# SP main loop rolled up per pair of batches, with residual-row traffic moved to the ScalarE queue and the ScalarE loop rotated

A Trainium2 kernel in raw Bass, reviewed for correctness before it was run.

## The reference

~~~python
import numpy as np
import jax
import jax.numpy as jnp
def _softmax(x, axis=-1):
    return jax.nn.softmax(x, axis=axis)
def _gelu(x):
    return jax.nn.gelu(x, approximate=True)
def _silu(x):
    return jax.nn.silu(x)
def _sigmoid(x):
    return jax.nn.sigmoid(x)
def _layernorm(x, axis=-1, eps=1e-05):
    m = jnp.mean(x, axis=axis, keepdims=True)
    v = jnp.var(x, axis=axis, keepdims=True)
    return (x - m) / jnp.sqrt(v + eps)
def _scatter_add(tgt, idx, src, axis=0):
    return tgt.at[idx].add(src)
def _segment_sum(src, seg, n):
    return jax.ops.segment_sum(src, seg, n)
kernel_name = 'mk_cond_resid_d4_seqx_r8_33adcc'
def setup_inputs(seed: int=0):
    np.random.seed(seed)
    _w = jnp.asarray
    def _rec_inputs():
        import jax
        import jax.numpy as jnp
        _rk = jax.random.key(seed)
        x = -7.109e-05 + 0.9999 * jax.random.normal(jax.random.fold_in(_rk, 1), (64, 32, 512), jnp.float32)
        _lenS = 32 - jax.random.randint(jax.random.fold_in(_rk, 7), (64,), 0, max(1, 32 // 4) + 1, jnp.int32)
        _lenS2 = 32 - jax.random.randint(jax.random.fold_in(_rk, 8), (64,), 0, max(1, 32 // 4) + 1, jnp.int32)
        itok_B_0_15 = jax.random.randint(jax.random.fold_in(_rk, 11), (64,), 0, 16, jnp.int32)
        itok_B_6_15 = jax.random.randint(jax.random.fold_in(_rk, 12), (64,), 6, 16, jnp.int32)
        itok_Bx16_0_63 = jax.random.randint(jax.random.fold_in(_rk, 13), (64, 16), 0, 64, jnp.int32)
        itok_B_207_1644 = jax.random.randint(jax.random.fold_in(_rk, 14), (64,), 207, 1645, jnp.int32)
        return (x, itok_B_0_15, itok_B_6_15, itok_Bx16_0_63, itok_B_207_1644)
    x, itok_B_0_15, itok_B_6_15, itok_Bx16_0_63, itok_B_207_1644 = _rec_inputs()
    def _L0_cond_setup():
        import jax, jax.numpy as jnp
        import numpy as np
        B, C, T = (64, 32, 512)
        S, D = (16, 32)
        key = jax.random.key(seed)
        k1, k2, k3 = jax.random.split(key, 3)
        x = jax.random.normal(k1, (B, C, T), dtype=jnp.float32)
        condition = jax.random.randint(k2, (B,), 0, S, dtype=jnp.int64)
        bound = float(np.sqrt(6.0 / C))
        weights = jax.random.uniform(k3, (S, C, D), dtype=jnp.float32, minval=-bound, maxval=bound)
        return {'x': x, 'condition': condition, 'weights': weights}
    _L0_cond_all = _L0_cond_setup()
    _L0_cond_in = {k: v for k, v in _L0_cond_all.items() if k in ('weights',)}
    del _L0_cond_all
    def _L1_cond_setup():
        import jax, jax.numpy as jnp
        import numpy as np
        B, S, D_IN, D_OUT = (4, 256, 512, 512)
        RANK, MAX_LORAS = (16, 32)
        key = jax.random.key(seed)
        ks = jax.random.split(key, 6)
        x = jax.random.normal(ks[0], (B, S, D_IN), dtype=jnp.float32)
        adapter_ids = jax.random.randint(ks[1], (B,), 0, MAX_LORAS)
        base_weight = jax.random.normal(ks[2], (D_OUT, D_IN), dtype=jnp.float32) * D_IN ** (-0.5)
        base_bias = jax.random.normal(ks[3], (D_OUT,), dtype=jnp.float32) * 0.01
        lora_A_w = jax.random.normal(ks[4], (MAX_LORAS, RANK, D_IN), dtype=jnp.float32) * D_IN ** (-0.5)
        lora_B_w = jax.random.normal(ks[5], (MAX_LORAS, D_OUT, RANK), dtype=jnp.float32) * RANK ** (-0.5)
        return {'x': x, 'adapter_ids': adapter_ids, 'base_weight': base_weight, 'base_bias': base_bias, 'lora_A_w': lora_A_w, 'lora_B_w': lora_B_w}
    _L1_cond_all = _L1_cond_setup()
    _L1_cond_in = {k: v for k, v in _L1_cond_all.items() if k in ('base_weight', 'base_bias', 'lora_A_w', 'lora_B_w')}
    del _L1_cond_all
    def _L2_cond_setup():
        import jax, jax.numpy as jnp
        import numpy as np
        B, S, HID = (4, 128, 512)
        D, HQ, HK = (128, 32, 8)
        PAGES, PSIZE, NPP = (64, 32, 16)
        THETA = 10000.0
        EPS = 1e-06
        SCALE = 1.0 / float(np.sqrt(D))
        def _rmsnorm(t, w):
            var = jnp.mean(t * t, axis=-1, keepdims=True)
            return t * jax.lax.rsqrt(var + EPS) * w
        def _rope(t, pos):
            inv_freq = 1.0 / THETA ** (jnp.arange(0, D, 2, dtype=jnp.float32) / D)
            freqs = pos[..., None].astype(jnp.float32) * inv_freq
            cos = jnp.cos(freqs)[:, :, None, :]
            sin = jnp.sin(freqs)[:, :, None, :]
            t1, t2 = (t[..., :D // 2], t[..., D // 2:])
            return jnp.concatenate([t1 * cos - t2 * sin, t2 * cos + t1 * sin], axis=-1)
        key = jax.random.key(seed)
        ks = jax.random.split(key, 10)
        x = jax.random.normal(ks[0], (B, S, HID), jnp.float32)
        Wq = jax.random.normal(ks[1], (HQ * D, HID), jnp.float32) * 0.02
        Wk = jax.random.normal(ks[2], (HK * D, HID), jnp.float32) * 0.02
        Wv = jax.random.normal(ks[3], (HK * D, HID), jnp.float32) * 0.02
        Wo = jax.random.normal(ks[4], (HID, HQ * D), jnp.float32) * 0.02
        q_norm_w = jax.random.uniform(ks[5], (D,), jnp.float32)
        k_norm_w = jax.random.uniform(ks[6], (D,), jnp.float32)
        k_cache = jax.random.normal(ks[7], (PAGES, PSIZE, HK, D), jnp.float32)
        v_cache = jax.random.normal(ks[8], (PAGES, PSIZE, HK, D), jnp.float32)
        block_table = jnp.arange(B * NPP, dtype=jnp.int32).reshape(B, NPP)
        cache_seqlens = jax.random.randint(ks[9], (B,), 0, 475).astype(jnp.int32)
        return dict(x=x, Wq=Wq, Wk=Wk, Wv=Wv, Wo=Wo, q_norm_w=q_norm_w, k_norm_w=k_norm_w, k_cache=k_cache, v_cache=v_cache, block_table=block_table, cache_seqlens=cache_seqlens)
    _L2_cond_all = _L2_cond_setup()
    _L2_cond_in = {k: v for k, v in _L2_cond_all.items() if k in ('Wq', 'Wk', 'Wv', 'Wo', 'q_norm_w', 'k_norm_w', 'k_cache', 'v_cache')}
    del _L2_cond_all
    def _L3_cond_setup():
        import jax, jax.numpy as jnp
        import numpy as np
        NUM_CONDITIONS = 16
        IN_CH = 32
        OUT_CH = 32
        B = 64
        T = 512
        key = jax.random.key(seed)
        k_x, k_w, k_c = jax.random.split(key, 3)
        x = jax.random.normal(k_x, (B, IN_CH, T), dtype=jnp.float32)
        bound = float(np.sqrt(6.0 / IN_CH))
        weights = jax.random.uniform(k_w, (NUM_CONDITIONS, IN_CH, OUT_CH), dtype=jnp.float32, minval=-bound, maxval=bound)
        condition = jax.random.randint(k_c, (B,), 0, NUM_CONDITIONS, dtype=jnp.int64)
        return {'x': x, 'weights': weights, 'condition': condition}
    _L3_cond_all = _L3_cond_setup()
    _L3_cond_in = {k: v for k, v in _L3_cond_all.items() if k in ('weights',)}
    del _L3_cond_all
    return {'x': x, 'itok_B_0_15': itok_B_0_15, 'itok_B_6_15': itok_B_6_15, 'itok_Bx16_0_63': itok_Bx16_0_63, 'itok_B_207_1644': itok_B_207_1644, 'L0_cond_weights': _L0_cond_in['weights'], 'L1_cond_base_weight': _L1_cond_in['base_weight'], 'L1_cond_base_bias': _L1_cond_in['base_bias'], 'L1_cond_lora_A_w': _L1_cond_in['lora_A_w'], 'L1_cond_lora_B_w': _L1_cond_in['lora_B_w'], 'L2_cond_Wq': _L2_cond_in['Wq'], 'L2_cond_Wk': _L2_cond_in['Wk'], 'L2_cond_Wv': _L2_cond_in['Wv'], 'L2_cond_Wo': _L2_cond_in['Wo'], 'L2_cond_q_norm_w': _L2_cond_in['q_norm_w'], 'L2_cond_k_norm_w': _L2_cond_in['k_norm_w'], 'L2_cond_k_cache': _L2_cond_in['k_cache'], 'L2_cond_v_cache': _L2_cond_in['v_cache'], 'L3_cond_weights': _L3_cond_in['weights']}
def reference(x, itok_B_0_15, itok_B_6_15, itok_Bx16_0_63, itok_B_207_1644, L0_cond_weights, L1_cond_base_weight, L1_cond_base_bias, L1_cond_lora_A_w, L1_cond_lora_B_w, L2_cond_Wq, L2_cond_Wk, L2_cond_Wv, L2_cond_Wo, L2_cond_q_norm_w, L2_cond_k_norm_w, L2_cond_k_cache, L2_cond_v_cache, L3_cond_weights):
    import jax
    import jax.numpy as jnp
    def _L0_cond_ref(x, condition, weights):
        import jax, jax.numpy as jnp
        import numpy as np
        B, C, T = (64, 32, 512)
        S, D = (16, 32)
        W = weights[condition]
        return jnp.einsum('bct,bcd->bdt', x, W)
    def _L1_cond_ref(x, adapter_ids, base_weight, base_bias, lora_A_w, lora_B_w):
        import jax, jax.numpy as jnp
        import numpy as np
        B, S, D_IN, D_OUT = (4, 256, 512, 512)
        RANK, MAX_LORAS = (16, 32)
        result = jnp.einsum('bsd,od->bso', x, base_weight) + base_bias
        A = lora_A_w[adapter_ids]
        Bw = lora_B_w[adapter_ids]
        h = jnp.einsum('bsd,brd->bsr', x, A)
        lora_out = jnp.einsum('bsr,bor->bso', h, Bw)
        result = result + lora_out
        return result.astype(x.dtype)
    def _L2_cond_ref(x, Wq, Wk, Wv, Wo, q_norm_w, k_norm_w, k_cache, v_cache, block_table, cache_seqlens):
        import jax, jax.numpy as jnp
        import numpy as np
        B, S, HID = (4, 128, 512)
        D, HQ, HK = (128, 32, 8)
        PAGES, PSIZE, NPP = (64, 32, 16)
        THETA = 10000.0
        EPS = 1e-06
        SCALE = 1.0 / float(np.sqrt(D))
        def _rmsnorm(t, w):
            var = jnp.mean(t * t, axis=-1, keepdims=True)
            return t * jax.lax.rsqrt(var + EPS) * w
        def _rope(t, pos):
            inv_freq = 1.0 / THETA ** (jnp.arange(0, D, 2, dtype=jnp.float32) / D)
            freqs = pos[..., None].astype(jnp.float32) * inv_freq
            cos = jnp.cos(freqs)[:, :, None, :]
            sin = jnp.sin(freqs)[:, :, None, :]
            t1, t2 = (t[..., :D // 2], t[..., D // 2:])
            return jnp.concatenate([t1 * cos - t2 * sin, t2 * cos + t1 * sin], axis=-1)
        bsz, seqlen, _ = x.shape
        q = jnp.einsum('bsd,ed->bse', x, Wq).reshape(bsz, seqlen, HQ, D)
        k = jnp.einsum('bsd,ed->bse', x, Wk).reshape(bsz, seqlen, HK, D)
        v = jnp.einsum('bsd,ed->bse', x, Wv).reshape(bsz, seqlen, HK, D)
        q = _rmsnorm(q, q_norm_w)
        k = _rmsnorm(k, k_norm_w)
        pos = cache_seqlens[:, None] + jnp.arange(seqlen)[None, :]
        q = _rope(q, pos)
        k = _rope(k, pos)
        L = NPP * PSIZE
        kc = k_cache[block_table].reshape(bsz, L, HK, D)
        vc = v_cache[block_table].reshape(bsz, L, HK, D)
        k_all = jnp.concatenate([kc, k], axis=1)
        v_all = jnp.concatenate([vc, v], axis=1)
        valid_c = jnp.arange(L)[None, :] < cache_seqlens[:, None]
        valid = jnp.concatenate([valid_c, jnp.ones((bsz, seqlen), dtype=bool)], axis=1)
        rep = HQ // HK
        k_all = jnp.repeat(k_all, rep, axis=2)
        v_all = jnp.repeat(v_all, rep, axis=2)
        scores = jnp.einsum('bqhd,bkhd->bhqk', q, k_all) * SCALE
        scores = jnp.where(valid[:, None, None, :], scores, -1e+30)
        probs = jax.nn.softmax(scores, axis=-1)
        o = jnp.einsum('bhqk,bkhd->bqhd', probs, v_all)
        o = o.reshape(bsz, seqlen, HQ * D)
        return jnp.einsum('bse,de->bsd', o, Wo)
    def _L3_cond_ref(x, weights, condition):
        import jax, jax.numpy as jnp
        import numpy as np
        NUM_CONDITIONS = 16
        IN_CH = 32
        OUT_CH = 32
        B = 64
        T = 512
        W = weights[condition]
        return jnp.einsum('bct,bcd->bdt', x, W)
    x = x + _L0_cond_ref(x, itok_B_0_15, L0_cond_weights)
    x = x + _L1_cond_ref(x, itok_B_6_15, L1_cond_base_weight, L1_cond_base_bias, L1_cond_lora_A_w, L1_cond_lora_B_w)
    x = x + _L2_cond_ref(x, L2_cond_Wq, L2_cond_Wk, L2_cond_Wv, L2_cond_Wo, L2_cond_q_norm_w, L2_cond_k_norm_w, L2_cond_k_cache, L2_cond_v_cache, itok_Bx16_0_63, itok_B_207_1644)
    x = x + _L3_cond_ref(x, L3_cond_weights, itok_B_0_15)
    return x
_drawn_inputs = setup_inputs
def setup_inputs(seed=0):
    import zlib
    import numpy as np
    out = dict(_drawn_inputs(seed))
    spreads = {}
    factors = {'L1_cond_base_bias': 8.0,
     'L2_cond_Wq': 4.15,
     'L2_cond_Wk': 8.0,
     'L2_cond_Wv': 8.0,
     'L2_cond_q_norm_w': 7.211,
     'L2_cond_k_norm_w': 8.0,
     'L2_cond_k_cache': 4.24}
    for name, (base, spread) in spreads.items():
        noise = np.random.default_rng([zlib.crc32(name.encode()), seed]).standard_normal(out[name].shape)
        drawn = base * np.exp(spread * noise) if base else spread * noise
        out[name] = jnp.asarray(drawn.astype(out[name].dtype))
    for name, factor in factors.items():
        out[name] = (out[name] * factor).astype(out[name].dtype)
    return out
~~~

## The kernel before

This version passed the check below.

Parts that the change does not touch are left out, as marked.

~~~python
from contextlib import ExitStack
import concourse.bass as bass
import numpy as np
from concourse import mybir
F32 = mybir.dt.float32
F32R = mybir.dt.float32r
I32 = mybir.dt.int32
ALU = mybir.AluOpType
ACT = mybir.ActivationFunctionType
B, C, T = 64, 32, 512
D, HQ, HK = 128, 32, 8
REP = HQ // HK
PAGES, PSIZE, NPP = 64, 32, 16
L = NPP * PSIZE
RANK, LORAS = 16, 32
CONDS = 16
P = 128
BT = P // C
NT = B // BT
HC = T // P
KW = (NPP + 1) * PSIZE
HW = 4 * P
QKB = HQ // 4 + HK // 4
VB = HK // 4
UG = BT * HK
NU = B * HK
SPLIT_AT = 5
SPLIT_LAG = 4
FIRST_AT = {8: 0, 13: 1}
LAG = 3
ROT = 24
H2 = HQ // 2
WO_AT = {u: 1 if u in (7, 8, 15, 16, 23, 24, 30, 31) else 2 for u in range(4, UG)}
WO_FROM, at = {}, 0
for u in WO_AT:
    WO_FROM[u], at = at, at + WO_AT[u]
assert at == 3 * H2
HEADS_AT = {2: (1, 3, 0), 5: (1, 0, 1), 6: (1, 1, 1), 8: (1, 2, 1), 10: (1, 3, 1), 18: (0, 0, 0), 21: (0, 1, 0), 26: (0, 2, 0)}
RESIDUAL = UG - 1
TURN = 6
WO_SPLIT = 8
SCALE = 1.0 / float(np.sqrt(D))
EPS = 1e-6
NEG = -1e30
TWO_PI = 2.0 * np.pi
C1 = 6.28125
C2 = float(np.float32(1.93500518798828125e-3))
C3 = float(np.float32(TWO_PI - 6.28125 - 1.93500518798828125e-3))
ROUND = 1.5 * 2.0 ** 23
PI_IN = float(np.nextafter(np.float32(np.pi), np.float32(0)))
def ge(eng, sem, val):
    if not isinstance(val, int) or val > 0:
        eng.wait_ge(sem, val)
def build(nc, x, cond_row, id_row, bt_row, idx_pages, seq_tok, seq_all, w0, w3, wb, bias,
          lora_a, lora_b, wqk, wv, wo, qn, kn, kT_cache, v_cache, ident_c, eye_c, iota_c, row_c, invf_c,
          hmask_c, out):
    ctx = ExitStack()
    with ctx:
        def sb(name, shape, dt=F32):
            return ctx.enter_context(nc.sbuf_tensor(name, shape, dt))
        def rounded(name, region_at, offset, n):
            return nc.alloc_sbuf_tensor_at(name, [P, n], F32R, offset=region_at + 4 * offset)
        def sem(name):
            return ctx.enter_context(nc.semaphore(name))
        qkT_d = nc.dram_tensor("qkT_d", (B, D, QKB, P), F32, kind="Internal").ap()
        v_d = nc.dram_tensor("v_d", (REP, NT * P, VB, D), F32, kind="Internal").ap()
        oT_d = nc.dram_tensor("oT_d", (NT, D, BT, T), F32, kind="Internal").ap()
        x2_d = nc.dram_tensor("x2_d", (NT, P, T), F32, kind="Internal").ap()
        atA = -(-nc.sbuf_base // 32) * 32
        regA = sb("regA", [P, HQ * T])
        x2T_hi, x2T_lo = (rounded(f"x2T_{part}", atA, i * HC * NT * P, HC * NT * P)[:, :].rearrange("p (c n) -> p c n", c=HC)
                          for i, part in enumerate(("hi", "lo")))
        WSZ = H2 * T
        wo_hi, wo_lo = (rounded(f"wo_{part}", atA, i * WSZ, WSZ)[:, :] for i, part in enumerate(("hi", "lo")))
        wo_raw = regA[:, WSZ:2 * WSZ]
        KSZ, VSZ, OSZ = (NPP + 1) * HK * PSIZE, 4 * HK * D, VB * D
        KV = KSZ + VSZ + OSZ
        atK = -(-nc.sbuf_base // 32) * 32
        regK = sb("regK", [P, 2 * KV])
        k_sb = [regK[:, i * KV:i * KV + KSZ].rearrange("p (s h t) -> p s h t", s=NPP + 1, h=HK) for i in range(2)]
        v_sb = [regK[:, i * KV + KSZ:i * KV + KSZ + VSZ].rearrange("p (k n) -> p k n", k=4) for i in range(2)]
        vo_sb = [regK[:, i * KV + KSZ + VSZ:(i + 1) * KV] for i in range(2)]
        wo3_raw = regK[:, 0:WSZ]
        wo3_lo = rounded("wo3_lo", atK, 0, WSZ)[:, :]
        o3_raw = [regK[:, KV + i * H2 * P:KV + (i + 1) * H2 * P] for i in range(2)]
        o3_parts = [rounded(f"o3_{part}", atK, KV + (2 + i) * H2 * P, H2 * P)[:, :] for i, part in enumerate(("hi", "lo"))]
        tabs = regK[:, KV:KV + 4 * NT * D].rearrange("p (k t d) -> p k t d", k=4, t=NT)
# ... lines 88 to 103 left out
        la_sb = inK(LORAS * HC * RANK).rearrange("p (k n) -> p k n", k=LORAS)
        ids = inK(B)[0:1, :].bitcast(I32)
        CSZ = 12 * T + 7 * KW + 2 * HW + 2 * H2 * P + 4 * T + 3 * P
        atC = -(-nc.sbuf_base // 32) * 32
        regC = sb("regC", [P, CSZ])
        at[0] = 0
        def inC(n):
# ... lines 111 to 131 left out
        hmask = qr_sb[0][0:BT * RANK, 2 * P:3 * P]
        invf, seqi = qr_sb[0][:, 3 * P:3 * P + D // 2], qr_sb[0][:, 3 * P + D // 2:4 * P].bitcast(I32)
        idxi = qr_sb[1][:, 0:B * 4].bitcast(I32)
        at[0] = 0
        q_sb = [inC(HK * P) for _ in range(2)]
        w3_sb = q_sb[0][:, 0:CONDS * C].rearrange("p (k d) -> p k d", k=CONDS)
        o_st = inC(T)
        x2r = inC(T)
        pT_sb = [inC(L) for _ in range(2)]
        q_hi, q_lo = [parts("q_hi0", HW)], [parts("q_lo0", HW)]
# ... lines 142 to 158 left out
        o3_hi, o3_lo = ((y, x) for x, y in zip((oT_hi, oT_lo), o3_parts))
        xy = [o_st, x2r]
        mask = sb("mask", [P, KW])
        ident = sb("ident", [P, P])
        iota = sb("iota", [P, L])
        rowc = sb("rowc", [P, 1])
        seqt = sb("seqt", [P, NT], I32)
        pos = sb("pos", [P, NT])
        seqf = sb("seqf", [P, B])
        HD = D // 2
        ang, turns, red = (regK[:, KV + (i + 4) * NT * HD:KV + (i + 5) * NT * HD] for i in range(3))
        idx_all = sb("idx_all", [P, (B + 1) * 4], I32)
        idx = [sb(f"idx{i}", [P, 4], I32) for i in range(4)]
        cond = sb("cond", [1, B], I32)
        btab = sb("btab", [1, BT * NPP], I32)
        btab0 = sb("btab0", [1, 2 * NPP], I32)
        bd3 = [pT_sb[i][:, 0:P] for i in range(2)]
        ss = sb("ss", [P, 4, 4])
        sd = sb("sd", [P, 4, 4])
        rstd = sb("rstd", [P, 4, 4])
        epsc = sb("epsc", [P, 1])
        nmx = sb("nmx", [P, 4])
        rs = sb("rs", [P, 4])
        rinv = sb("rinv", [P, 4])
        warm = sb("warm", [P, 2])
        hold = sb("hold", [P, 4])
        S = ctx.enter_context(nc.psum_tensor("S", [P, 1024], F32))
        oP = ctx.enter_context(nc.psum_tensor("oP", [P, 2048], F32))
        bank2 = [ctx.enter_context(nc.psum_tensor(f"bank{i}", [P, 512], F32)) for i in range(6, 8)]
# ... lines 188 to 209 left out
        s_x2lo = sem("s_x2lo")
        s_khi, s_klo = sem("s_khi"), sem("s_klo")
        s_vp, s_vc = sem("s_vp"), sem("s_vc")
        s_vst = [sem(f"s_vst{i}") for i in range(2)]
        s_pj, s_ss, s_sd, s_rstd = sem("s_pj"), sem("s_ss"), sem("s_sd"), sem("s_rstd")
        s_rot, s_qr, s_tq, s_qT = sem("s_rot"), sem("s_qr"), sem("s_tq"), sem("s_qT")
        s_qst = [sem(f"s_qst{i}") for i in range(2)]
        s_wo_in, s_wohi, s_wolo = sem("s_wo_in"), sem("s_wohi"), sem("s_wolo")
        s_idx = sem("s_idx")
        s_k = [sem(f"s_k{i}") for i in range(2)]
        s_q = [sem(f"s_q{i}") for i in range(2)]
        s_v = [sem(f"s_v{i}") for i in range(2)]
        s_vs = [sem(f"s_vs{i}") for i in range(2)]
        s_qhi, s_qp = sem("s_qhi"), sem("s_qp")
        s_mask, s_qk, s_mx, s_exp, s_ri, s_p = (sem(f"s_{x}") for x in ("mask", "qk", "mx", "exp", "ri", "p"))
        s_ta, s_tb, s_evA, s_evB = sem("s_ta"), sem("s_tb"), sem("s_evA"), sem("s_evB")
        s_pv, s_po = sem("s_pv"), sem("s_po")
        s_ost, s_ostst = sem("s_ost"), sem("s_ostst")
        s_oraw, s_hi, s_lo, s_woh = sem("s_oraw"), sem("s_hi"), sem("s_lo"), sem("s_woh")
        s_wo, s_x2r, s_x2y, s_x2yst = sem("s_wo"), sem("s_x2r"), sem("s_x2y"), sem("s_x2yst")
        s_o3 = [sem(f"s_o3{i}") for i in range(2)]
        s_xy = [sem(f"s_xy{i}") for i in range(2)]
        s_o3hi, s_o3lo, s_wo3, s_x3 = sem("s_o3hi"), sem("s_o3lo"), sem("s_wo3"), sem("s_x3")
        s_bd3 = [sem(f"s_bd3{i}") for i in range(2)]
        s_w3, s_tabin = sem("s_w3"), sem("s_tabin")
        s_l3, s_out, s_outst = sem("s_l3"), sem("s_out"), sem("s_outst")
        LATE = 16 * 10
        KLOAD = 16 * (NPP + 1)
        block = ctx.enter_context(nc.Block())
        def tile(i, j):
            return i + j // 4, j % 4, i * 4 + j
        HI_COUNT = {k: i + 1 for i, k in enumerate(((0, 0), (1, 0), (2, 0), (3, 0), (0, 1), (1, 1), (2, 1), (3, 1)))}
        LO_COUNT = [HI_COUNT[b, 1] for b in range(BT)]
        def heads_of(o, b, half):
            return o.rearrange("p (j r n) -> p j r n", j=4, n=P)[:, 2 * half:2 * half + 2, :, b * C:(b + 1) * C]
        def raw_of(b, half):
            return o_raw[b].rearrange("p (j r s) -> p j r s", j=4, s=C)[:, 2 * half:2 * half + 2, :, :]
        @block.sync
        def _(sp):
            SP = [mybir.EngineType.SP]
# ... lines 250 to 252 left out
            def load_x(i, j):
                i, j, t = tile(i, j)
                sp.dma_start(x_sb[j], x[bass.ds(t, 1)].rearrange("a p n -> p (a n)")).then_inc(s_xin[j], 16)
            def load_b(i, j):
                i, j, t = tile(i, j)
                _, rows = nc.values_load_multi_w_load_instructions(
                    ids[0:1, bass.ds(t * BT, BT)], engines=SP, min_val=0, max_val=LORAS - 1)
                for b in range(BT):
                    sp.dma_start(b4[j][b * RANK:(b + 1) * RANK, :],
                                 lora_b[bass.ds(rows[b], 1)].rearrange("a r n -> r (a n)")).then_inc(s_bin[j], 16)
            load_x(0, 0)
            sp.dma_start(wb_sb, wb.rearrange("p c n -> p (c n)")).then_inc(s_wb, 16)
# ... lines 265 to 277 left out
            for j in range(4):
                sp.wait_ge(s_mm1, j + 1)
                load_b(1, j)
            sp.wait_ge(s_w, 16)
            sp.dma_start(w_raw[1], wv[1].rearrange("p c n -> p (c n)")).then_inc(s_w, 16)
            with sp.Fori(2, NT // 4) as i:
                for j in range(4):
                    sp.wait_ge(s_tx1, i * 4 - 3 + j)
                    load_x(i, j)
                    sp.wait_ge(s_mm1, i * 4 - 3 + j)
                    load_b(i, j)
            for dst, src in ((seqt[:], seq_tok), (invf, invf_c), (rowc[:], row_c), (qn_sb[:, 0, :], qn), (qn_sb[:, 1, :], kn),
                             (btab0[:], bt_row[:, 0:2 * NPP]), (btab[:], bt_row[:, 2 * NPP:(2 + BT) * NPP]), (iota[:], iota_c), (seqi, seq_all), (idxi, idx_pages)):
                sp.dma_start(dst, src).then_inc(s_late, 16)
            sp.wait_ge(s_late, LATE)
            for j in range(VB):
                for t in range(NT):
                    sp.wait_ge(s_vc, j * NT + t + 1)
                    sp.dma_start(v_d[:, t * P:(t + 1) * P, j, :].rearrange("r p d -> p r d"),
                                 st_sb[t % 2].rearrange("p (r d) -> p r d", r=REP)).then_inc(s_vst[t % 2], 16)
                sp.wait_ge(s_vp, (j + 1) * NT)
                sp.wait_ge(s_w, 16 * (2 + j))
                sp.dma_start(w_raw[j], wqk[j].rearrange("p c n -> p (c n)")).then_inc(s_w, 16)
            def load_table(g):
                sp.dma_start(btab[:], bt_row[0:1, bass.ds(g * (BT * NPP) + 2 * NPP, BT * NPP)]).then_inc(s_tabin, 16)
            def load_pages(table, par, first=0, count=NPP):
                _, pages = nc.values_load_multi_w_load_instructions(table, engines=SP, min_val=0, max_val=PAGES - 1)
                for n in range(count):
                    sp.dma_start(k_sb[par][:, first + n, :, :].rearrange("p h t -> p (h t)"),
                                 kT_cache[bass.ds(pages[n], 1)].rearrange("a p n -> p (a n)")).then_inc(s_k[par], 16)
            def load_own_k(b, par):
                sp.dma_start(k_sb[par][:, NPP, :, :].rearrange("p h t -> p (h t)"),
                             qkT_d[bass.ds(b, 1), :, HK:QKB, :].rearrange("a p e n -> p (a e n)")).then_inc(s_k[par], 16)
            def load_q(b, par):
                sp.dma_start(q_sb[par][:, :],
                             qkT_d[bass.ds(b, 1), :, 0:HK, :].rearrange("a p e n -> p (a e n)")).then_inc(s_q[par], 16)
            def load_own_v(b, par):
                for r in range(REP):
                    sp.dma_start(vo_sb[par][r * C:(r + 1) * C, :],
                                 v_d[r, bass.ds(b * C, C), :, :].rearrange("p j d -> p (j d)")).then_inc(s_vs[par], 16)
            sp.wait_ge(s_x2T, NT)
            for j in range(4):
                sp.wait_ge(s_x2st[j], 16 * (NT // 4))
            load_pages(btab0[0:1, 0:NPP], 0)
            def store_qk(e, t):
                sp.wait_ge(s_qT, e * NT + t + 1)
                sp.dma_start(qkT_d[t * BT:(t + 1) * BT, :, bass.ds(e, 1), :].rearrange("b p a n -> p b (a n)"),
                             st_sb[t % 2].rearrange("p (b n) -> p b n", b=BT)).then_inc(s_qst[t % 2], 16)
            with sp.Fori(0, (QKB - 2) // 2) as ee:
                for k in range(2):
                    e = ee * 2 + k
                    for t in range(NT):
                        store_qk(e, t)
                        if t == NT - LAG:
                            sp.dma_start(w_raw[k],
                                         wqk[bass.ds(e + 2, 1)].rearrange("a p c n -> p (a c n)")).then_inc(s_w, 16)
            for t in range(NT):
                store_qk(QKB - 2, t)
            for t in range(NT):
                store_qk(QKB - 1, t)
                if t == 2:
                    for j in range(2):
                        sp.wait_ge(s_vst[j], 16 * VB * NT // 2)
                    sp.wait_ge(s_qst[0], 16 * ((QKB - 1) * NT // 2 + 1))
                    load_own_k(0, 0)
                    load_q(0, 0)
                    load_own_v(0, 0)
                if 4 <= t < 12:
                    load_pages(btab0[0:1, NPP + (t - 4) * 2:NPP + (t - 3) * 2], 1, (t - 4) * 2, 2)
            load_own_k(1, 1)
            load_q(1, 1)
            load_own_v(1, 1)
            for j in range(2):
                sp.wait_ge(s_qst[j], 16 * QKB * NT // 2)
            sp.dma_start(wo_raw, wo[0]).then_inc(s_wo_in, 16)
            def group(g, first, last):
                for k in range(BT):
                    b = g * BT + (k + 2)
                    if not (last and k >= 2):
                        if k == 0:
                            ge(sp, s_tabin, g * 16)
                        sp.wait_ge(s_qp, g * (2 * BT) + 2 * (k + 1))
                        load_q(b, k % 2)
                        sp.wait_ge(s_klo, g * UG + HK * (k + 1))
                        load_own_k(b, k % 2)
                        load_pages(btab[0:1, k * NPP:(k + 1) * NPP], k % 2)
                        sp.wait_ge(s_po, g * BT + (k + 1))
                        load_own_v(b, k % 2)
                    if k == 3 and not last:
                        load_table(g + 1)
                    if k == 1 and not first:
                        ge(sp, s_x2yst, g * 16 - 16)
                        sp.dma_start(x2r, x2_d[bass.ds(g - 1, 1)].rearrange("a p n -> p (a n)")).then_inc(s_x2r, 16)
                    sp.wait_ge(s_ost, g * BT + (k + 1))
                    sp.dma_start(oT_d[bass.ds(g, 1), :, k, :].rearrange("a p n -> p (a n)"), o_st).then_inc(s_ostst, 16)
                    if last and k == 2:
                        sp.wait_ge(s_klo, NU - HK)
                        sp.wait_ge(s_qp, (NU - HK) // 4)
                        sp.wait_ge(s_po, B - 1)
                        sp.dma_start(wo3_raw, wo[1]).then_inc(s_wo_in, 16)
                    if k == 3 and not first:
                        sp.wait_ge(s_x2y, g)
                        sp.dma_start(x2_d[bass.ds(g - 1, 1)].rearrange("a p n -> p (a n)"), x2r).then_inc(s_x2yst, 16)
            group(0, True, False)
            with sp.Fori(1, NT - 1) as g:
                group(g, False, False)
            group(NT - 1, False, True)
            sp.wait_ge(s_x2yst, 16 * NT - 16)
            sp.dma_start(x2r, x2_d[NT - 1]).then_inc(s_x2r, 16)
            sp.wait_ge(s_klo, NU)
            sp.wait_ge(s_qp, NU // 4)
            sp.wait_ge(s_po, B)
            sp.wait_ge(s_ostst, 16 * 3 * BT)
            sp.dma_start(w3_sb, w3).then_inc(s_w3, 16)
            def load_o(g, i):
                sp.dma_start(o3_raw[i], oT_d[bass.ds(g, 1)].rearrange("a p b n -> p (a b n)")).then_inc(s_o3[i], 16)
            def load_xy(g, i):
                sp.dma_start(xy[i], x2_d[bass.ds(g, 1)].rearrange("a p n -> p (a n)")).then_inc(s_xy[i], 16)
            def store_out(g, i):
                sp.wait_ge(s_out, g + 1)
                sp.dma_start(out[bass.ds(g, 1)].rearrange("a p n -> p (a n)"), xy[i]).then_inc(s_outst, 16)
            for i in range(2):
                load_o(i, i)
            sp.wait_ge(s_x2y, NT)
            sp.dma_start(x2_d[NT - 1], x2r).then_inc(s_x2yst, 16)
            sp.wait_ge(s_x2yst, 16 * NT)
            for i in range(2):
                load_xy(i, i)
            sp.wait_ge(s_ostst, 16 * B)
            sp.wait_ge(s_o3lo, 1)
            load_o(2, 0)
            def turn_over(g, i, ahead):
                if ahead:
                    sp.wait_ge(s_o3lo, g + 2)
                    load_o(g + 3, 1 - i)
                store_out(g, i)
                sp.wait_ge(s_outst, g * 16 + 16)
                load_xy(g + 2, i)
            with sp.Fori(0, NT // 2 - 2) as gg:
                for i in range(2):
                    turn_over(gg * 2 + i, i, True)
            turn_over(NT - 4, 0, True)
            turn_over(NT - 3, 1, False)
            for i in range(2):
                store_out(NT - 2 + i, i)
            sp.wait_ge(s_outst, 16 * NT)
        @block.gpsimd
        def _(pool):
            PL = [mybir.EngineType.Pool]
            pool.wait_ge(s_ids, 32)
            pool.wait_ge(s_la, 16)
            def pick(i, j):
                ge(pool, s_hmm, i * 4 - 3 + j)
                _, rows = nc.values_load_multi_w_load_instructions(
                    ids[0:1, bass.ds(i * 16 + 4 * j, BT)], engines=PL, min_val=0, max_val=LORAS - 1)
                for b in range(BT):
                    nc.gpsimd.tensor_copy(a4[j][:, :, b * RANK:(b + 1) * RANK],
                                          la_sb[:, bass.ds(rows[b], 1), :].rearrange("p a (c r) -> p (a c) r", c=HC))\
                        .then_inc(s_pick[j], 1)
            for j in range(4):
                pick(0, j)
            with pool.Fori(1, NT // 4) as i:
                for j in range(4):
                    pick(i, j)
# ... lines 442 to 444 left out
            def next_idx(b, k, m):
                nc.gpsimd.tensor_copy(idx[k][:, m:m + 1], idx_all[:, bass.ds(b * 4 + m, 1)]).then_inc(s_idx, 1)
            def gather_v(k, par, m):
                nc.gpsimd.indirect_dma_start(
                    out=v_sb[par][:, m, :], out_offset=None, in_=v_cache,
                    in_offset=bass.IndirectOffsetOnAxis(ap=idx[k][:, m:m + 1], axis=0)).then_inc(s_v[par], 16)
            pool.wait_ge(s_idx0, 1)
            for b in range(3):
# ... lines 453 to 466 left out
            with pool.Fori(1, QKB - 1) as e:
                for t in range(NT):
                    add_halves(e, t)
            def step(g, u):
                fixed = isinstance(g, int)
                k, m = (u - 10) // HK, (u - 10) % HK
                if m < 4 and not (fixed and not 2 <= g * BT + k + 2 < B):
                    b = g * BT + (k + 2)
                    if m == 0:
                        pool.wait_ge(s_idx, b * 4 + 4)
                        pool.wait_ge(s_po, g * BT + (k + 1))
                    else:
                        pool.wait_ge(s_ta, g * UG + u)
                    next_idx(b + 1, (k + 3) % 4, m)
                    gather_v((k + 2) % 4, k % 2, m)
# ... lines 482 to 492 left out
            for u in range(ROT, UG):
                step(NT - 1, u)
            pool.wait_ge(s_po, B)
            for i in range(2):
                nc.gpsimd.memset(bd3[i], 0.0).then_inc(s_zero3, 1)
        @block.scalar
        def _(act):
            def pick(dst, table, tile, done):
                _, cs = nc.values_load_multi_w_load_instructions(
                    cond[0:1, bass.ds(tile * BT, BT)], engines=[mybir.EngineType.Activation], min_val=0, max_val=CONDS - 1)
                for b in range(BT):
                    at = slice(b * C, (b + 1) * C)
                    nc.scalar.copy(dst[at, at], table[at, bass.ds(cs[b], 1), :].rearrange("p a d -> p (a d)")).then_inc(done, 1)
            def x1_turned(i, j):
                i, j, t = tile(i, j)
# ... lines 508 to 514 left out
            def x2_turned(i, j):
                i, j, t = tile(i, j)
                act.wait_ge(s_tx2, t + 1)
                nc.scalar.copy(x2T_hi[:, :, bass.ds(t * P, P)],
                               bank[6 + j % 2].rearrange("p (c n) -> p c n", c=HC)).then_inc(s_x2T, 1)
                act.dma_start(x2_d[bass.ds(t, 1)].rearrange("a p n -> p (a n)"), x2_sb[j]).then_inc(s_x2st[j], 16)
            def split_w(block, k, c):
                if c == 0:
                    act.wait_ge(s_w, 16 * block + 16)
                at = slice(c * T, (c + 1) * T)
                nc.scalar.copy(w_hi[k][:, at], w_raw[k][:, at]).then_inc(s_whi, 1)
            def round1a(i, first, last):
                for j in range(4):
                    if not (last and j == 3):
# ... lines 529 to 592 left out
            block_qk(0, 0)
            with act.Fori(0, QKB // 2 - 1) as ee:
                block_qk(ee * 2 + 1, 1)
                block_qk(ee * 2 + 2, 0)
            def split_k(n, u, pair):
                b, h = u // HK % 2, u % HK
                if h == 0:
                    act.wait_ge(s_k[b], pair * KLOAD + KLOAD)
                ge(act, s_qk, n - 1)
                nc.scalar.copy(k_hi[u % 2].rearrange("p (s t) -> p s t", t=PSIZE), k_sb[b][:, :, h, :]).then_inc(s_khi, 1)
            def split_q(m, u, pair):
                b, h = u // HK % 2, u % HK
                if h == 0:
                    act.wait_ge(s_q[b], pair * 16 + 16)
                ge(act, s_qk, m * 4 - 4)
                nc.scalar.copy(q_hi[u // 4 % 2], q_sb[b][:, h * P:h * P + HW]).then_inc(s_qhi, 1)
# ... lines 609 to 613 left out
            def out_heads(g, b):
                act.wait_ge(s_po, g * BT + (b + 1))
                ge(act, s_lo, g * 8 - 8 + LO_COUNT[b])
                nc.scalar.copy(o_raw[b].rearrange("p (j r s) -> p j r s", j=4, s=C), o_heads[0]).then_inc(s_oraw, 1)
                ge(act, s_ostst, g * (16 * BT) + 16 * b)
                nc.scalar.copy(o_st.rearrange("p (j r s) -> p j r s", j=4, s=C), o_heads[1]).then_inc(s_ost, 1)
            def heads_high(g, b, half):
                act.wait_ge(s_oraw, g * BT + (b + 1))
                if b == 0 and half == 0:
                    ge(act, s_woh, g)
                if b == 0 and half == 1:
                    ge(act, s_wo, g)
                nc.scalar.copy(heads_of(oT_hi, b, half), raw_of(b, half)).then_inc(s_hi, 1)
            def own_turned(m):
                act.wait_ge(s_tb, m + 1)
                ge(act, s_po, m)
                nc.scalar.copy(pTo_sb, pT[:, 0:2 * P]).then_inc(s_evB, 1)
            def split_wo(half, h, raw):
                if h == 0:
                    act.wait_ge(s_wo_in, 16 * half + 16)
                at = slice(h * T, (h + 1) * T)
                nc.scalar.copy(wo_hi[:, at], raw[:, at]).then_inc(s_wohi, 1)
            def step(g, u):
                n = g * UG + u
                fixed = isinstance(n, int)
                if u % HK == 0 and not (fixed and n == 0):
                    own_turned(g * BT + (u // HK - 1))
                if u % HK == 1 and not (fixed and n == 1):
                    out_heads(*((g, u // HK - 1) if u > 1 else (g - 1, BT - 1)))
                if not (fixed and n + 1 >= NU):
                    exps(n + 1, u + 1)
                if u % HK != 1 and not (fixed and n + 4 >= NU):
                    split_k(n + 4, u + 4, g * 2 + (u + 4) // (2 * HK))
                act.wait_ge(s_ta, n + 1)
                ge(act, s_pv, n - 1)
                nc.scalar.copy(pT_sb[u % 2], pT).then_inc(s_evA, 1)
                if u % HK == 1 and not (fixed and n + 4 >= NU):
                    split_k(n + 4, u + 4, g * 2 + (u + 4) // (2 * HK))
                if u % 4 == 3 and not (fixed and n + 5 >= NU):
                    split_q(g * (UG // 4) + (u // 4 + 2), u + 5, g * 2 + (u + 5) // (2 * HK))
                if u in HEADS_AT:
                    back, b, half = HEADS_AT[u]
                    if not (fixed and g < back):
                        heads_high(g - back, b, half)
            for t in range(NT):
                if t + LAG < NT:
                    squares(QKB - 1, t + LAG)
                if t in FIRST_AT:
                    if FIRST_AT[t] == 0:
                        split_q(0, 0, 0)
                    split_k(FIRST_AT[t], FIRST_AT[t], 0)
                if t == NT - LAG:
                    nc.scalar.activation(warm[:, 1:2], warm[:, 0:1], ACT.Exp)
                if t == NT - 1:
                    exps(0, 0)
                    split_k(2, 2, 0)
                evac(QKB - 1, t)
            split_k(3, 3, 0)
            split_q(1, 4, 0)
            for u in range(UG):
                step(0, u)
                if 0 <= u - WO_SPLIT < H2:
                    split_wo(0, u - WO_SPLIT, wo_raw)
            with act.Fori(1, NT - 1) as g:
                for u in range(UG):
                    step(g, u)
            for u in range(UG):
                step(NT - 1, u)
            own_turned(B - 1)
            out_heads(NT - 1, BT - 1)
            for u in list(HEADS_AT)[:5]:
                heads_high(NT - 1, *HEADS_AT[u][1:])
            def high(g, i):
                act.wait_ge(s_o3[i], (g - i) * 8 + 16)
                ge(act, s_wo3, g - 1)
                nc.scalar.copy(o3_hi[i].rearrange("p (r b s) -> p b r s", b=BT, s=C),
                               o3_raw[i].rearrange("p (b r s) -> p b r s", b=BT, s=C)).then_inc(s_o3hi, 1)
                ge(act, s_l3, g - 1)
                pick(bd3[i], w3_sb, g, s_bd3[i])
            act.wait_ge(s_late, LATE)
            act.wait_ge(s_zero3, 2)
            act.wait_ge(s_w3, 16)
            high(0, 0)
            act.wait_ge(s_wo, NT)
            for h in range(H2):
                split_wo(1, h, wo3_raw)
            high(1, 1)
            with act.Fori(1, NT // 2) as gg:
                for i in range(2):
                    high(gg * 2 + i, i)
        @block.vector
        def _(dve):
# ... lines 706 to 723 left out
            def x2_low(i, j):
                i, j, t = tile(i, j)
                at = bass.ds(t * P, P)
                dve.wait_ge(s_x2T, t + 1)
                nc.vector.tensor_tensor(x2T_lo[:, :, at], bank[6 + j % 2].rearrange("p (c n) -> p c n", c=HC),
# ... lines 729 to 735 left out
            for j in range(4):
                nc.vector.memset(bd0[j], 0.0).then_inc(s_zero, 1)
                nc.vector.memset(hT[j][BT * RANK:BT * RANK + 1, :], 1.0).then_inc(s_ones, 1)
            def round1a(i, first, last):
                for j in range(4):
                    own_rank(i, j)
# ... lines 742 to 765 left out
            x2_low(NT // 4 - 1, 3)
            dve.wait_ge(s_late, LATE)
            link(nc.vector.tensor_copy(pos[:], seqt[:]))
            link(nc.vector.tensor_scalar(pos[:], pos[:], rowc[:], None, ALU.add))
# ... lines 770 to 786 left out
            nc.vector.memset(idx_all[:, B * 4:], 0.0)
            nc.vector.tensor_scalar(idx_all[:, 0:B * 4], idxi, float(PSIZE), rowc[:], ALU.mult, ALU.add).then_inc(s_idx0, 1)
            dve.wait_ge(s_sin, 2)
            sin3, cos3 = (trig[k].rearrange("p (t f) -> p t f", t=NT) for k in range(2))
# ... lines 791 to 822 left out
            def split_k(n, u):
                b, h = u // HK % 2, u % HK
                dve.wait_ge(s_khi, n + 1)
                lo, hi = (k[u % 2].rearrange("p (s t) -> p s t", t=PSIZE) for k in (k_lo, k_hi))
                nc.vector.tensor_tensor(lo, k_sb[b][:, :, h, :], hi.bitcast(F32), ALU.subtract).then_inc(s_klo, 1)
            def split_q(m, u):
                b, h, i = u // HK % 2, u % HK, u // 4 % 2
                dve.wait_ge(s_qhi, m + 1)
                nc.vector.tensor_tensor(q_lo[i], q_sb[b][:, h * P:h * P + HW], q_hi[i].bitcast(F32), ALU.subtract)\
                    .then_inc(s_qp, 1)
            def masked_max(n, u, b):
                if u % HK == 0:
# ... lines 835 to 852 left out
            def residual(g):
                dve.wait_ge(s_wo, g + 1)
                dve.wait_ge(s_x2r, g * 16 + 16)
                nc.vector.tensor_tensor(x2r, yP, x2r, ALU.add).then_inc(s_x2y, 1)
            def split_wo(half, h, lo, raw):
                dve.wait_ge(s_wohi, half * H2 + h + 1)
                at = slice(h * T, (h + 1) * T)
                nc.vector.tensor_tensor(lo[:, at], raw[:, at], wo_hi[:, at].bitcast(F32), ALU.subtract).then_inc(s_wolo, 1)
            def step(g, u):
                n = g * UG + u
                fixed = isinstance(n, int)
# ... lines 864 to 940 left out
        def _(pe):
# ... lines 942 to 974 left out
            def turn2(i, j):
# ... lines 976 to 978 left out
                transposes(bank[6 + j % 2], x2_sb[j]).then_inc(s_tx2, 1)
            def round1a(i, first, last):
                for j in range(4):
                    if not (last and j == 3):
# ... lines 983 to 1030 left out
            def score(n, u, m):
                pe.wait_ge(s_klo, n + 1)
                if u % 4 == 0:
                    pe.wait_ge(s_qp, m + 1)
                ge(pe, s_mx, n)
                head = slice(u % 4 * P, (u % 4 + 1) * P)
# ... lines 1037 to 1050 left out
            def turn_own(g, u):
                pe.wait_ge(s_evA, g * UG + u + 1)
                for k in range(2):
                    last = nc.tensor.transpose(pT[:, k * P:(k + 1) * P], po_sb[u // HK % 2 * 2 + k], ident[:])
                last.then_inc(s_tb, 1)
            def values(g, u):
                n = g * UG + u
                b, h, j = u // HK % 2, u % HK, u % 4
                if h == 0:
                    pair = g * 2 + u // (2 * HK)
                    pe.wait_ge(s_v[b], pair * 64 + 64)
                    ge(pe, s_oraw, g * BT + u // HK)
                    ge(pe, s_ost, g * BT + u // HK)
# ... lines 1064 to 1069 left out
                if h == HK - 1:
                    pe.wait_ge(s_vs[b], (g * 2 + u // (2 * HK)) * 64 + 64)
                    pe.wait_ge(s_evB, g * BT + (u // HK + 1))
                    for k in range(2):
                        for r in range(4):
                            rows, at = slice(r * C, (r + 1) * C), r * 512 + k * P
                            last = nc.tensor.matmul(oP[:, at:at + P], vo_sb[b][rows, k * D:(k + 1) * D],
                                                    pTo_sb[rows, k * P:(k + 1) * P], start=False, stop=(k == 1))
                    last.then_inc(s_po, 1)
            def split_product(dst, o, w, h, first, last):
                rows, cols = slice(h * P, (h + 1) * P), slice(h * T, (h + 1) * T)
                for m, (a, c) in enumerate(((0, 0), (0, 1), (1, 0))):
                    done = nc.tensor.matmul(dst, o[a][:, rows], w[c][:, cols], start=(first and m == 0), stop=(last and m == 2))
                return done
            def out_proj(g, first, count):
                if first == 0:
                    pe.wait_ge(s_lo, g * 8 + HI_COUNT[3, 0])
                    pe.wait_ge(s_wolo, H2)
                    ge(pe, s_x2y, g)
                for i in range(first, first + count):
# ... lines 1090 to 1096 left out
                    if i == 3 * H2 - 1:
                        last.then_inc(s_wo, 1)
            def step(g, u):
                n = g * UG + u
                fixed = isinstance(n, int)
# ... lines 1102 to 1130 left out
            out_proj(NT - 1, 0, 3 * H2)
            def out_proj3(g, i, first):
                pe.wait_ge(s_o3lo, g + 1)
                ge(pe, s_x3, g - 1)
# ... lines 1135 to 1139 left out
            def mix3(g, i):
                pe.wait_ge(s_x3, g + 1)
                pe.wait_ge(s_bd3[i], (g - i) * 2 + BT)
                nc.tensor.matmul(bank[2 + i], bd3[i], xy[i], start=True, stop=True).then_inc(s_l3, 1)
            out_proj3(0, 0, True)
            out_proj3(1, 1, False)
# ... lines 1146 to 1151 left out
def kernel(x, itok_B_0_15, itok_B_6_15, itok_Bx16_0_63, itok_B_207_1644, L0_cond_weights, L1_cond_base_weight,
# ... lines 1153 to 1162 left out
    arrays = {
# ... lines 1164 to 1170 left out
        "w0": np.tile(np.asarray(L0_cond_weights).transpose(1, 0, 2), (BT, 1, 1)),
        "w3": np.tile(np.asarray(L3_cond_weights).transpose(1, 0, 2), (BT, 1, 1)),
# ... lines 1173 to 1184 left out
        "eye_c": np.tile(np.eye(C, dtype=np.float32), (BT, 1)),
        "iota_c": np.tile(np.arange(L, dtype=np.float32), (P, 1)),
        "row_c": (np.arange(P) % C).astype(np.float32).reshape(P, 1),
        "invf_c": np.tile((1.0 / 10000.0 ** (np.arange(0, D, 2) / D)).astype(np.float32), (P, 1)),
# ... lines 1189 to 1192 left out
    aps = {k: nc.dram_tensor(k, v.shape, mybir.dt.from_np(v.dtype), kind="ExternalInput").ap() for k, v in arrays.items()}
    aps["out"] = nc.dram_tensor("out", (NT, P, T), F32, kind="ExternalOutput").ap()
# ... lines 1195 to 1198 left out
~~~

## The change

The attention phase's SP program becomes one short loop over pairs of batches instead of three unrolled variants of a four-batch group. The page table shrinks to two batches per load, and `oT_d` is indexed by batch so that the loop needs no group index. Loading and storing the residual rows `x2r` moves to the ScalarE DMA queue, at fixed steps `ROWS_IN` and `ROWS_OUT`. The ScalarE loop is rotated by `TURN` steps, so the back edge falls at another place.

~~~diff
--- before.py
+++ after.py
@@ -36,8 +36,9 @@
     WO_FROM[u], at = at, at + WO_AT[u]
 assert at == 3 * H2
 HEADS_AT = {2: (1, 3, 0), 5: (1, 0, 1), 6: (1, 1, 1), 8: (1, 2, 1), 10: (1, 3, 1), 18: (0, 0, 0), 21: (0, 1, 0), 26: (0, 2, 0)}
 RESIDUAL = UG - 1
+ROWS_OUT, ROWS_IN = 4, 12
 TURN = 6
 WO_SPLIT = 8
 SCALE = 1.0 / float(np.sqrt(D))
 EPS = 1e-6
@@ -63,9 +64,9 @@
         def sem(name):
             return ctx.enter_context(nc.semaphore(name))
         qkT_d = nc.dram_tensor("qkT_d", (B, D, QKB, P), F32, kind="Internal").ap()
         v_d = nc.dram_tensor("v_d", (REP, NT * P, VB, D), F32, kind="Internal").ap()
-        oT_d = nc.dram_tensor("oT_d", (NT, D, BT, T), F32, kind="Internal").ap()
+        oT_d = nc.dram_tensor("oT_d", (B, D, T), F32, kind="Internal").ap()
         x2_d = nc.dram_tensor("x2_d", (NT, P, T), F32, kind="Internal").ap()
         atA = -(-nc.sbuf_base // 32) * 32
         regA = sb("regA", [P, HQ * T])
         x2T_hi, x2T_lo = (rounded(f"x2T_{part}", atA, i * HC * NT * P, HC * NT * P)[:, :].rearrange("p (c n) -> p c n", c=HC)
@@ -169,9 +170,9 @@
         ang, turns, red = (regK[:, KV + (i + 4) * NT * HD:KV + (i + 5) * NT * HD] for i in range(3))
         idx_all = sb("idx_all", [P, (B + 1) * 4], I32)
         idx = [sb(f"idx{i}", [P, 4], I32) for i in range(4)]
         cond = sb("cond", [1, B], I32)
-        btab = sb("btab", [1, BT * NPP], I32)
+        btab = sb("btab", [1, 2 * NPP], I32)
         btab0 = sb("btab0", [1, 2 * NPP], I32)
         bd3 = [pT_sb[i][:, 0:P] for i in range(2)]
         ss = sb("ss", [P, 4, 4])
         sd = sb("sd", [P, 4, 4])
@@ -232,9 +233,9 @@
         s_o3hi, s_o3lo, s_wo3, s_x3 = sem("s_o3hi"), sem("s_o3lo"), sem("s_wo3"), sem("s_x3")
         s_bd3 = [sem(f"s_bd3{i}") for i in range(2)]
         s_w3, s_tabin = sem("s_w3"), sem("s_tabin")
         s_l3, s_out, s_outst = sem("s_l3"), sem("s_out"), sem("s_outst")
-        LATE = 16 * 10
+        LATE = 16 * 9
         KLOAD = 16 * (NPP + 1)
         block = ctx.enter_context(nc.Block())
         def tile(i, j):
             return i + j // 4, j % 4, i * 4 + j
@@ -286,9 +287,9 @@
                     load_x(i, j)
                     sp.wait_ge(s_mm1, i * 4 - 3 + j)
                     load_b(i, j)
             for dst, src in ((seqt[:], seq_tok), (invf, invf_c), (rowc[:], row_c), (qn_sb[:, 0, :], qn), (qn_sb[:, 1, :], kn),
-                             (btab0[:], bt_row[:, 0:2 * NPP]), (btab[:], bt_row[:, 2 * NPP:(2 + BT) * NPP]), (iota[:], iota_c), (seqi, seq_all), (idxi, idx_pages)):
+                             (btab0[:], bt_row[:, 0:2 * NPP]), (iota[:], iota_c), (seqi, seq_all), (idxi, idx_pages)):
                 sp.dma_start(dst, src).then_inc(s_late, 16)
             sp.wait_ge(s_late, LATE)
             for j in range(VB):
                 for t in range(NT):
@@ -297,10 +298,10 @@
                                  st_sb[t % 2].rearrange("p (r d) -> p r d", r=REP)).then_inc(s_vst[t % 2], 16)
                 sp.wait_ge(s_vp, (j + 1) * NT)
                 sp.wait_ge(s_w, 16 * (2 + j))
                 sp.dma_start(w_raw[j], wqk[j].rearrange("p c n -> p (c n)")).then_inc(s_w, 16)
-            def load_table(g):
-                sp.dma_start(btab[:], bt_row[0:1, bass.ds(g * (BT * NPP) + 2 * NPP, BT * NPP)]).then_inc(s_tabin, 16)
+            def load_table(h):
+                sp.dma_start(btab[:], bt_row[0:1, bass.ds(h * (2 * NPP) + 2 * NPP, 2 * NPP)]).then_inc(s_tabin, 16)
             def load_pages(table, par, first=0, count=NPP):
                 _, pages = nc.values_load_multi_w_load_instructions(table, engines=SP, min_val=0, max_val=PAGES - 1)
                 for n in range(count):
                     sp.dma_start(k_sb[par][:, first + n, :, :].rearrange("p h t -> p (h t)"),
@@ -349,56 +350,50 @@
             load_own_v(1, 1)
             for j in range(2):
                 sp.wait_ge(s_qst[j], 16 * QKB * NT // 2)
             sp.dma_start(wo_raw, wo[0]).then_inc(s_wo_in, 16)
-            def group(g, first, last):
-                for k in range(BT):
-                    b = g * BT + (k + 2)
-                    if not (last and k >= 2):
-                        if k == 0:
-                            ge(sp, s_tabin, g * 16)
-                        sp.wait_ge(s_qp, g * (2 * BT) + 2 * (k + 1))
-                        load_q(b, k % 2)
-                        sp.wait_ge(s_klo, g * UG + HK * (k + 1))
-                        load_own_k(b, k % 2)
-                        load_pages(btab[0:1, k * NPP:(k + 1) * NPP], k % 2)
-                        sp.wait_ge(s_po, g * BT + (k + 1))
-                        load_own_v(b, k % 2)
-                    if k == 3 and not last:
-                        load_table(g + 1)
-                    if k == 1 and not first:
-                        ge(sp, s_x2yst, g * 16 - 16)
-                        sp.dma_start(x2r, x2_d[bass.ds(g - 1, 1)].rearrange("a p n -> p (a n)")).then_inc(s_x2r, 16)
-                    sp.wait_ge(s_ost, g * BT + (k + 1))
-                    sp.dma_start(oT_d[bass.ds(g, 1), :, k, :].rearrange("a p n -> p (a n)"), o_st).then_inc(s_ostst, 16)
-                    if last and k == 2:
-                        sp.wait_ge(s_klo, NU - HK)
-                        sp.wait_ge(s_qp, (NU - HK) // 4)
-                        sp.wait_ge(s_po, B - 1)
-                        sp.dma_start(wo3_raw, wo[1]).then_inc(s_wo_in, 16)
-                    if k == 3 and not first:
-                        sp.wait_ge(s_x2y, g)
-                        sp.dma_start(x2_d[bass.ds(g - 1, 1)].rearrange("a p n -> p (a n)"), x2r).then_inc(s_x2yst, 16)
-            group(0, True, False)
-            with sp.Fori(1, NT - 1) as g:
-                group(g, False, False)
-            group(NT - 1, False, True)
-            sp.wait_ge(s_x2yst, 16 * NT - 16)
-            sp.dma_start(x2r, x2_d[NT - 1]).then_inc(s_x2r, 16)
+            def pair(h):
+                for k in range(2):
+                    b = h * 2 + k
+                    if k == 0:
+                        sp.wait_ge(s_tabin, h * 16 + 16)
+                    sp.wait_ge(s_qp, b * 2 + 2)
+                    load_q(b + 2, k)
+                    sp.wait_ge(s_klo, b * HK + HK)
+                    load_own_k(b + 2, k)
+                    load_pages(btab[0:1, k * NPP:(k + 1) * NPP], k)
+                    if k == 1:
+                        load_table(h + 1)
+                    sp.wait_ge(s_po, b + 1)
+                    load_own_v(b + 2, k)
+                    store_heads(b)
+            def store_heads(b):
+                sp.wait_ge(s_ost, b + 1)
+                sp.dma_start(oT_d[bass.ds(b, 1)].rearrange("a p n -> p (a n)"), o_st).then_inc(s_ostst, 16)
+            load_table(0)
+            with sp.Fori(0, B // 2 - 1) as h:
+                pair(h)
+            store_heads(B - 2)
+            sp.wait_ge(s_klo, NU - HK)
+            sp.wait_ge(s_qp, (NU - HK) // 4)
+            sp.wait_ge(s_po, B - 1)
+            sp.dma_start(wo3_raw, wo[1]).then_inc(s_wo_in, 16)
+            store_heads(B - 1)
             sp.wait_ge(s_klo, NU)
             sp.wait_ge(s_qp, NU // 4)
             sp.wait_ge(s_po, B)
             sp.wait_ge(s_ostst, 16 * 3 * BT)
             sp.dma_start(w3_sb, w3).then_inc(s_w3, 16)
             def load_o(g, i):
-                sp.dma_start(o3_raw[i], oT_d[bass.ds(g, 1)].rearrange("a p b n -> p (a b n)")).then_inc(s_o3[i], 16)
+                sp.dma_start(o3_raw[i].rearrange("p (b n) -> p b n", b=BT), oT_d[bass.ds(g * BT, BT)].rearrange("b p n -> p b n")).then_inc(s_o3[i], 16)
             def load_xy(g, i):
                 sp.dma_start(xy[i], x2_d[bass.ds(g, 1)].rearrange("a p n -> p (a n)")).then_inc(s_xy[i], 16)
             def store_out(g, i):
                 sp.wait_ge(s_out, g + 1)
                 sp.dma_start(out[bass.ds(g, 1)].rearrange("a p n -> p (a n)"), xy[i]).then_inc(s_outst, 16)
             for i in range(2):
                 load_o(i, i)
+            sp.wait_ge(s_tabin, B // 2 * 16)
             sp.wait_ge(s_x2y, NT)
             sp.dma_start(x2_d[NT - 1], x2r).then_inc(s_x2yst, 16)
             sp.wait_ge(s_x2yst, 16 * NT)
             for i in range(2):
@@ -623,8 +618,14 @@
                     ge(act, s_woh, g)
                 if b == 0 and half == 1:
                     ge(act, s_wo, g)
                 nc.scalar.copy(heads_of(oT_hi, b, half), raw_of(b, half)).then_inc(s_hi, 1)
+            def load_rows(g):
+                ge(act, s_x2yst, g * 16)
+                act.dma_start(x2r, x2_d[bass.ds(g, 1)].rearrange("a p n -> p (a n)")).then_inc(s_x2r, 16)
+            def store_rows(g):
+                act.wait_ge(s_x2y, g + 1)
+                act.dma_start(x2_d[bass.ds(g, 1)].rearrange("a p n -> p (a n)"), x2r).then_inc(s_x2yst, 16)
             def own_turned(m):
                 act.wait_ge(s_tb, m + 1)
                 ge(act, s_po, m)
                 nc.scalar.copy(pTo_sb, pT[:, 0:2 * P]).then_inc(s_evB, 1)
@@ -650,8 +651,12 @@
                 if u % HK == 1 and not (fixed and n + 4 >= NU):
                     split_k(n + 4, u + 4, g * 2 + (u + 4) // (2 * HK))
                 if u % 4 == 3 and not (fixed and n + 5 >= NU):
                     split_q(g * (UG // 4) + (u // 4 + 2), u + 5, g * 2 + (u + 5) // (2 * HK))
+                if u == ROWS_OUT and not (fixed and g < 2):
+                    store_rows(g - 2)
+                if u == ROWS_IN and not (fixed and g < 1):
+                    load_rows(g - 1)
                 if u in HEADS_AT:
                     back, b, half = HEADS_AT[u]
                     if not (fixed and g < back):
                         heads_high(g - back, b, half)
@@ -673,13 +678,19 @@
             for u in range(UG):
                 step(0, u)
                 if 0 <= u - WO_SPLIT < H2:
                     split_wo(0, u - WO_SPLIT, wo_raw)
+            for u in range(TURN):
+                step(1, u)
             with act.Fori(1, NT - 1) as g:
-                for u in range(UG):
+                for u in range(TURN, UG):
                     step(g, u)
-            for u in range(UG):
+                for u in range(TURN):
+                    step(g + 1, u)
+            for u in range(TURN, UG):
                 step(NT - 1, u)
+            store_rows(NT - 2)
+            load_rows(NT - 1)
             own_turned(B - 1)
             out_heads(NT - 1, BT - 1)
             for u in list(HEADS_AT)[:5]:
                 heads_high(NT - 1, *HEADS_AT[u][1:])
~~~

## The check

The check is the build for the chip, then a run in the instruction-level simulator with its race detector on. The run must end, and the outputs must be finite and agree with the reference within bounds. The ways it can end:

A. it passes
B. a data race: two accesses to the same memory (SBUF, PSUM or DRAM) that nothing orders, a PSUM bank conflict among them
C. a semaphore race: a wait that different increments can meet, or an increment or clear that is not ordered with a wait and can change what the wait sees
D. deadlock or hang: instructions wait on each other for ever, whether the build finds the cycle, the simulator stops, or the run times out
E. NaN or inf turns up in an output or on the way
F. wrong values: finite, but they differ from the reference by more than the check allows
G. a read of memory that was never written or still holds another tile's data, or an access out of bounds
H. the build refuses the kernel: no space, an operand or instruction that the hardware rules do not allow, or a check of the builder such as low-precision accumulation
I. the chip stops the program with an error

## The review, before the run

**`x2r`, the buffer with a new owner (highest risk).**
- ScalarE loads it in `load_rows`, DVE adds into it in `residual`, and ScalarE stores it in `store_rows`.
- Load g waits for `s_x2yst` ≥ 16g, so all g earlier stores have landed. DVE waits for `s_x2r` ≥ 16g+16. Store g waits for `s_x2y` ≥ g+1. The three form a closed chain with one transfer in flight.
- Loads: trips g=1..14 give rows 0..13, `step(14+1, 12)` gives row 14, and the tail gives row 15.
- Stores: `step(g + 1, 4)` inside the loop gives rows 0..13, and the tail gives row 14. `step(1, 4)` is skipped by `fixed and g < 2`. SP stores row 15.
- That makes 16 increments, matching `sp.wait_ge(s_x2yst, 16 * NT)`. SP's increment depends on `s_x2y` ≥ 16 and therefore on load 15, so it cannot meet an earlier wait.

**First load into reused bytes.** `x2r` overlays buffers of the projection phase. At step (1,12) ScalarE has already waited for `s_q` of later batches. SP issued those loads after its full `s_qst` waits, and after the `s_x2st` waits that cover `x2_d`. The order is transitive.

**Deadlock through the new ScalarE waits.**
- `out_proj` for group g-1 ends at PE step (g,31). PE's `ge(pe, s_x2y, g)`, with the next projection starting at u=4, fits a residual at DVE step (g,31).
- ScalarE asks for it at (g+1,4), after that step's `s_ta` wait. By then PE and DVE are past (g,31).
- In the tail, `store_rows(NT - 2)` stands before `own_turned(B - 1)`. It would hang only if PE's last piece of projection 14 came after `values(15, 31)`, which needs `s_evB`.
- ScalarE takes `own_turned` one step late and `s_po` two steps late, which suggests that values trail by one step. The projection piece then comes first. The PE step body is not shown, so this place deserves the least trust.

**ScalarE rotation.** `step(1, 0..5)`, then trips (g,6..31) and (g+1,0..5) for g=1..14, then `step(15, 6..31)`, cover each step once. Inside the loop no n+4 or n+5 reaches 512. `out_heads(g - 1, 3)`, `own_turned` and the `HEADS_AT` back references use the same totals as before.

**Page table.**
- `load_table(h)` reads entries 32h+32 to 32h+63, which are batches 2h+2 and 2h+3. Those are what `pair(h)` loads with `k`.
- The wait `h * 16 + 16` pairs with the load issued one trip earlier; `load_table(0)` covers the first trip. There are 32 loads, so 512 matches `B // 2 * 16`.
- The last load ends at entry 1056. The old `load_table(15)` also ended at 15·64+32+64 = 1056, so the bounds do not change.
- SP overwrites `btab` after its own register loads, whose values the preceding DMAs already use. The old code relied on the same order.

**SP counts.** `b * 2 + 2`, `b * HK + HK` and `b + 1` equal the old formulas with b = 4g+k. Loads cover batches 2..63. Stores cover 0..61 in the loop, then 62 and 63. `wo3_raw` keeps its three waits.

**`oT_d` layout.** `(B, D, T)` with `"b p n -> p b n"` fills `o3_raw` as [128, 4, 512], the same order that `high` splits. `load_o(0)` and `load_o(1)` need 8 stores and wait for 12; the rest wait for all 64.

**`o_st` as `xy[0]`.** `load_xy(0, 0)` still precedes the `s_ostst` 16·B wait, as in the passing version. SP still issues the last `x2_d` store after the `o_st` store on its own queue and waits for it.

**`LATE`.** The list now has nine entries, and `LATE` is 16·9.

**Numerics and space.** The arithmetic is unchanged, `btab` shrinks and no semaphore is added.

Chances: A 0.83, B 0.05, C 0.03, D 0.04, E 0.005, F 0.015, G 0.015, H 0.01, I 0.005.
Forecast: A.

## The result

The version passed the check. It also gave the right result on a Trainium2 chip.

## Which parts matter

Each of these was run through the same check:

- the change without its part at lines 290 to 302 (from `(btab0[:], bt_row[:, 0:2 * NPP]), (btab[:], bt_row[:, 2 * NPP:(2 + BT)`) of the kernel before: was refused by the build ("AssertionError: in_.size() = 64, out.size() = 32 in_.shape = (1, 64), out.shape = (1, 32) /   line 1206, in kernel: build(nc, **aps) /   line 248, in build: @block.sync")
- the change without its part at lines 353 to 393 (from `def group(g, first, last):`) of the kernel before: was refused by the build ("IndexError: too many indices for AP: access pattern is 3-dimensional, but 4 were indexed /   line 1213, in kernel: build(nc, **aps) /   line 248, in build: @block.sync")

## Why

The version passed the simulator with its race detector and gave the right result on a trn2 chip. The two runs with a part left out only show that the parts belong together. One was refused because a 64-entry source met the 32-entry `btab`, the other because a four-index access met the three-dimensional `oT_d`. Neither says anything about ordering, so the arguments below come from reading, and every slip named is not run.

**`x2r`.** Each residual row passes through it in a closed chain of ScalarE, DVE and, for the last store, SP.
- `load_rows` waits with `ge(act, s_x2yst, g * 16)`. DVE's `residual` waits for `s_x2r` at `g * 16 + 16`. `store_rows` waits with `act.wait_ge(s_x2y, g + 1)`.
- Apart from row 15's store, load and store share one queue, as they did on SP before. The Trainium skill's "DMA: Bandwidth & Descriptors" says that sharing a queue is no substitute for a completion semaphore: nothing orders DMAs across the 16 engines, and on one engine a later descriptor's completion shows that an earlier one has finished reading, not that it has finished writing. The `s_x2yst` wait is the order the code gives between a store and the next load into `x2r`; without it that order would rest on how the two transfers are split over the engines.

**Counts.**
- Loads at u = 12: trips g = 1..14 give rows 0..13, `step(NT - 1, 12)` gives row 14, and the tail gives row 15.
- Stores at u = 4: the `step(g + 1, u)` half of the loop gives rows 0..13, the tail gives row 14, and SP stores row 15.
- That is 16 increments of 16, which meets `sp.wait_ge(s_x2yst, 16 * NT)`.
- `s_x2yst` now has two raisers. SP's comes after `sp.wait_ge(s_x2y, NT)`, so after load 15, for which ScalarE waited for the other 15 stores. No wait can be met by the wrong increment.

**`ROWS_OUT` below `TURN`.** The guard `fixed and g < 2` works only for an integer g. Step 4 of group 1 runs in the integer prologue `step(1, u)` and is skipped. With `ROWS_OUT` at 6 or more, that step would fall into the first loop trip, where g is not an integer, and would ask for row -1.

**New waits on ScalarE.**
- At step (g+1, 4) it waits for `s_x2y` ≥ g. The old kernel already waited for `s_wo` ≥ g at step (g+1, 5), through `HEADS_AT[5] = (1, 0, 1)` and `ge(act, s_wo, g)`. The new wait comes one step sooner and also needs the row load issued at step (g, 12) and DVE's addition.
- The tail is tighter. `store_rows(NT - 2)` stands before `own_turned(B - 1)`, which raises the `s_evB` that PE's last `values` waits for. If PE had the end of projection 14 after that wait in its code, the two would wait for each other. PE's step body is left out; the pass shows that no such cycle exists.

**Page table.** `load_table(0)` comes before the loop and `load_table(h + 1)` comes in trip h, after the pages of k = 1 are read. At trip h exactly h + 1 loads have been issued, which fits `h * 16 + 16`. The 32 loads meet `B // 2 * 16`. The last one ends at entry 1056, as before.

**`LATE`.** The list has nine DMAs and `LATE` is 16 · 9. Left at 160, the wait would never be met.

**Heads.** `load_o` for groups 0 and 1 waits for 12 stores where 8 are needed. `out_heads` waits for all earlier `s_ostst` before it rewrites `o_st`, so only one head store is in flight and the count names which have landed.

**Not settled.** How much slack the ScalarE waits leave, whether the change is faster, and whether each new wait is needed on its own.

## On a chip

A simulator pass leaves open how DMAs overlap in time on a chip. One place is the reload of `o_st` by `load_xy(0, 0)`, which follows a wait for a later store on the same queue and not for the `o_st` store itself. This rests on the DMA skill page, by which a semaphore increment lands only after every earlier write of that SDMA engine, and on the later store using every engine that the `o_st` store uses; the chip run shown gave the right result.

## The review in hindsight

The forecast of A was right. The step that decided it was the `x2r` chain, worked out with trip numbers on both sides of the rotated loop: "Loads: trips g=1..14 give rows 0..13", and the same for the stores, up to 16 increments.

The deadlock argument was weaker than it needed to be. "By then PE and DVE are past (g,31)" leaned on step bodies that are left out. Printed lines give firmer ground: `HEADS_AT[5]` with `ge(act, s_wo, g)` already made ScalarE wait for the same projection one step later, so the new wait at step 4 adds to it the row load and DVE's addition. That comparison does not cover the place of the addition in DVE's step body, which is left out, or the tail, and the review rightly named the tail as the place that deserved the least trust.

The review noted that `step(1, 4)` is skipped, but not that this depends on `ROWS_OUT` being smaller than `TURN`. It also counted 12 stores against 8 needed without saying why a shared count identifies them: `out_heads` allows only one store of `o_st` in flight.

## What to carry to other kernels

When a loop is rotated, list for every guarded action which of its steps run with an integer index and which with a loop register, because a Python guard on an integer does nothing in the register half. When a buffer's DMAs move to another engine's queue, write the load, compute and store waits as one chain and count increments over prologue, loop and tail; the DMA skill page gives queue order no power to replace the completion semaphore. For a wait newly placed on an engine, look for a wait on the same progress that the passing version already had nearby, check what the new wait asks for beyond it, and examine most closely the tail, where the order differs.
